# A change to a kernel

A Trainium2 kernel in raw Bass. Each change is traced through the code before it is run; then its result is given, and at the end why.

## The inputs

From the reference program:

~~~python
kernel_name = 'mk_conv_preact_d4_conv_nchw64_r2_b1ac08'
~~~

The reference program's inputs, by name, type and shape:

~~~text
x: float32 [32, 32, 56, 56]
L0_conv_W: float32 [56, 56]
L1_conv_spatial_weight: float32 [25]
L2_conv_w: float32 [1, 1, 3]
L3_conv_temperature: float32 [4, 1, 1]
L3_conv_w_qkv: float32 [160, 32]
L3_conv_w_dw3: float32 [160, 1, 3, 3]
L3_conv_w_dw5: float32 [160, 1, 5, 5]
L3_conv_w_dw7: float32 [160, 1, 7, 7]
L3_conv_w_fuse: float32 [160, 480]
L3_conv_b_fuse: float32 [160]
L3_conv_w_proj: float32 [32, 32]
~~~

## The kernel

This version passes the check below. Parts that the changes do not touch are left out, as marked.

~~~python
from contextlib import ExitStack
from itertools import chain
import numpy as np
import concourse.bass as bass
from concourse import mybir
B, C, H, W = 32, 32, 56, 56
N = H * W
P = 128
TB = P // C
T = B // TB
CS = C // 2
UB = P // CS
# ... lines 13 to 20 left out
NF = 4
SEG = N // NF
TC = 112
NM = SEG // TC
EPS_GN = 1e-5
NWD = 5
NP = 4
ARENA = 48400
def network(n):
    stages, p = [], 1
    while p < n:
        k = p
        while k >= 1:
            pieces, full = [], n // (2 * p)
            rem, base = n - full * 2 * p, full * 2 * p
# ... lines 36 to 56 left out
def pair_views(buf, piece, unit):
    base, nb, sb, j0, ng, sg, w, d = piece
# ... lines 59 to 72 left out
def packed_view(buf, at, piece, unit):
    _, nb, sb, _, ng, sg, w, _ = piece
    r = buf[:, at * unit:(at + size(piece)) * unit]
    if sg == 0:
        return r if sb == 0 else r.rearrange("p (b k) -> p b k", b=nb)
    if sb == 0:
        return r.rearrange("p (g k) -> p g k", g=ng)
    return r.rearrange("p (b g k) -> p b g k", b=nb, g=ng)
def placed(stages):
    out, at = [], 0
    for pieces in stages:
        rows, here = [], 0
        for piece in pieces:
# ... lines 86 to 90 left out
def in_lots(stages):
    out = []
    for rows in stages:
        first, second = [], []
        for piece, at in rows:
            base, nb, sb, j0, ng, sg, w, d = piece
# ... lines 97 to 100 left out
            elif sb == 0 and base == 0:
                if sg == 0:
                    second.append((piece, at))
                else:
                    most = 512 // w
                    first.append(((base, nb, sb, j0, most, sg, w, d), at))
                    if ng > most:
                        second.append(((base, nb, sb, j0 + most * sg, ng - most, sg, w, d), at + most * w))
            elif base >= BIG:
                second.append((piece, at))
            else:
                most = BIG // sb
                first.append(((base, min(nb, most), sb, j0, ng, sg, w, d), at))
                if nb > most:
                    second.append(((base + most * sb, nb - most, sb, j0, ng, sg, w, d), at + most * ng * w))
        out.append((first, second))
    return out
def touched(lot):
    base = set()
    for (at, nb, sb, j0, ng, sg, w, d), _ in lot:
        for b in range(nb):
            for g in range(ng):
                for i in range(w):
                    low = at + b * sb + j0 + g * sg + i
                    base |= {low, low + d}
    return base
BIG = 2048
ROW_NET, ROW_PAIRS = placed(network(N))
ROW_LOTS = in_lots([rows for _, rows, _ in ROW_NET])
LAST_LEVEL = next(q for q, (_, rows, _) in enumerate(ROW_NET) if rows[0][0][7] == BIG)
# ... lines 131 to 134 left out
for q, (first, second) in enumerate(ROW_LOTS):
    assert sum(size(x) for x, _ in first + second) == ROW_NET[q][2]
# ... lines 137 to 139 left out
IMG_NET, IMG_PAIRS = placed(network(H))
TMP = max(max(n for _, _, n in ROW_NET), W * max(n for _, _, n in IMG_NET))
# ... lines 142 to 144 left out
def program(nc, x, wdct_t, keep, ident_in, same_batch, same_head, shifts, sw, gate_w, temp,
            wqkv, dw3, dw5, dw7, fuse_t, bias_in, proj_t, out):
    f32, u8 = mybir.dt.float32, mybir.dt.uint8
    ALU, ACT, AX = mybir.AluOpType, mybir.ActivationFunctionType, mybir.AxisListType
    ctx = ExitStack()
    with ctx:
# ... lines 151 to 161 left out
        row_masks = nc.dram_tensor("row_masks", (T, P, ROW_PAIRS), u8).ap()
        img_masks = nc.dram_tensor("img_masks", (U * 2, P, IMG_PAIRS * W), u8).ap()
# ... lines 164 to 168 left out
        xpad_u = xpad.rearrange("(u b c) n -> u b c n", b=UB, c=C)
        def sb(name, shape, dt=f32):
            return ctx.enter_context(nc.sbuf_tensor(name, shape, dt))
        arena = sb("arena", [P, ARENA])
        masks = sb("masks", [P, 4, TMP], u8)
        ident = sb("ident", [P, P])
        head1 = sb("head1", [P, P])
# ... lines 176 to 181 stand in the diff
        stats = sb("stats", [P, 7, 6])
        psum = ctx.enter_context(nc.psum_tensor("psum", [P, 8, 512], f32))
        def take(state, cols):
            at = state[0]
            state[0] += cols
            assert state[0] <= ARENA, state
            return arena[:, at:at + cols]
        sems = {}
        early = ctx.enter_context(ExitStack())
        def sem(name, scope=ctx):
            if name not in sems:
                sems[name] = scope.enter_context(nc.semaphore(name))
            return sems[name]
        round_done = sem("round_done")
        go = {n: sem("go_" + n) for n in ("pe", "act", "dve", "pool")}
        def end_round(eng, name):
            eng.drain().then_inc(round_done, 1)
            eng.wait_ge(go[name], 1)
            eng.sem_clear(go[name])
        def close_round(sp, used, names=("pe", "act", "dve", "pool")):
# ... lines 202 to 213 left out
        s_const, s_rows, s_imgw, s_img, s_ydct = (sem(n, early) for n in (
            "s_const", "s_rows", "s_imgw", "s_img", "s_ydct"))
        s_chain, s_sq_in, s_sq_out = sem("s_chain", early), sem("s_sq_in", early), sem("s_sq_out", early)
        s_dct1, s_dct1c, s_dct2, s_dct2c = (sem(n, early) for n in ("s_dct1", "s_dct1c", "s_dct2", "s_dct2c"))
        s_taps, s_wmm, s_wcp = sem("s_taps", early), sem("s_wmm", early), sem("s_wcp", early)
        s_zero, s_norm = sem("s_zero", early), sem("s_norm", early)
        setup_sems = [s_const, s_rows, s_imgw, s_img, s_ydct, s_chain, s_sq_in, s_sq_out,
                      s_dct1, s_dct1c, s_dct2, s_dct2c, s_taps, s_wmm, s_wcp, s_zero, s_norm]
        st = [0]
# ... lines 223 to 235 left out
        keep_sb = masks[:, 0, 0:2 * 8 * W].rearrange("p (c i j) -> p c i j", c=2, i=8)
# ... lines 237 to 243 left out
        def setup_sync(sp):
            for dst, src in ((ident[:, :], ident_in), (ones4, same_batch), (head1[:, :], same_head), (wdct[0:H, :], wdct_t),
# ... lines 246 to 248 left out
            for g, (c0, cn) in enumerate(parts):
# ... lines 250 to 254 left out
            for g, (c0, cn) in enumerate(parts):
# ... lines 256 to 273 left out
        def setup_vector(dve):
# ... lines 275 to 285 left out
            link(last)
            link(nc.vector.bn_aggr(small[0:NI, 0:2], stats[0:NI].rearrange("p a b -> p (a b)")))
            nc.vector.tensor_scalar_add(small[0:NI, 2:3], small[0:NI, 1:2], EPS_GN).then_inc(s_sq_in, 1)
            dve.wait_ge(s_sq_out, 1)
            link(nc.vector.reciprocal(small[0:NI, 4:5], small[0:NI, 3:4]))
            newton(link, small[0:NI, 4:5], small[0:NI, 2:3], small[0:NI, 5:6])
# ... lines 292 to 297 stand in the diff
                nc.vector.tensor_scalar_mul(diag[:, k, :], ident[:, :], swc[:, k:k + 1])
            link(nc.vector.tensor_scalar_mul(convm[:, :], shf[:, 0, :], gwc[:, 0:1]))
            for j in (1, 2):
                link(nc.vector.scalar_tensor_tensor(out=convm[:, :], in0=shf[:, j, :], scalar=gwc[:, j:j + 1],
                                                    in1=convm[:, :], op0=ALU.mult, op1=ALU.add))
            for size_, col, j in ((7, 34, 2), (5, 9, 1), (3, 0, 0)):
                edge = (7 - size_) // 2
                for g, (_, cn) in enumerate(parts):
# ... lines 306 to 324 left out
            for i in range(8):
                dve.wait_ge(s_dct2, i + 1)
                nc.vector.copy_predicated(yimg[0:H, 8 * i:8 * i + 8, :], keep_sb[0:H, i // 4, :, :],
                                          psum[0:H, 4 + i % 4, 0:448].rearrange("p (i j) -> p i j", j=W)).then_inc(s_dct2c, 1)
        def setup_scalar(act):
            act.wait_ge(s_sq_in, 1)
            nc.scalar.activation(small[0:NI, 3:4], small[0:NI, 2:3], ACT.Sqrt).then_inc(s_sq_out, 1)
            for i in range(8):
                act.wait_ge(s_dct1, i + 1)
                nc.scalar.activation(imgt[0:H, 8 * i:8 * i + 8, :],
                                     psum[0:H, i % 4, 0:448].rearrange("p (i j) -> p i j", j=W), ACT.Copy).then_inc(s_dct1c, 1)
            for g in range(NG):
                act.wait_ge(s_wmm, g + 1)
                nc.scalar.activation(wt[:, g, :], psum[:, g % 4, 0:O], ACT.Copy).then_inc(s_wcp, 1)
        def setup_tensor(pe):
            pe.wait_ge(s_const, 16 * CONSTS)
            pe.wait_ge(s_img, 32)
            for i in range(8):
                if i >= 4:
                    pe.wait_ge(s_dct1c, i - 3)
                for a in range(8):
                    last = nc.tensor.matmul(psum[0:H, i % 4, a * W:(a + 1) * W], imgs[0:H, 8 * i + a, :],
                                            wdct[0:H, :], start=True, stop=True)
                last.then_inc(s_dct1, 1)
            for i in range(8):
# ... lines 350 to 352 left out
                for a in range(8):
                    last = nc.tensor.matmul(psum[0:H, 4 + i % 4, a * W:(a + 1) * W], imgt[0:H, 8 * i + a, :],
# ... lines 355 to 357 left out
            for g in range(NG):
# ... lines 359 to 361 left out
                for j in range(4):
                    dx = 4 * (g % 2) + j
                    if dx < 7:
                        for q, (_, cn) in enumerate(parts):
# ... lines 366 to 370 left out
        a_x, a_y, a_st3, a_stp = sem("a_x", early), sem("a_y", early), sem("a_st3", early), sem("a_stp", early)
        a_ch, a_sqi, a_sqo, a_norm = sem("a_ch", early), sem("a_sqi", early), sem("a_sqo", early), sem("a_norm", early)
        a_sq, a_n2, a_n2e, a_nrm, a_nt = sem("a_sq", early), sem("a_n2", early), sem("a_n2e", early), sem("a_nrm", early), sem("a_nt", early)
        a_wide, a_rt, a_rni, a_sp = sem("a_wide", early), sem("a_rt", early), sem("a_rni", early), sem("a_sp", early)
        a_g0, a_q, a_pr, a_dot, a_s, a_g, a_acc, a_half = (sem(n, early) for n in (
            "a_g0", "a_q", "a_pr", "a_dot", "a_s", "a_g", "a_acc", "a_half"))
        a_yv, a_yc, a_e, a_x3, a_xp = sem("a_yv", early), sem("a_yc", early), sem("a_e", early), sem("a_x3", early), sem("a_xp", early)
        a_sems = [a_x, a_y, a_st3, a_stp, a_ch, a_sqi, a_sqo, a_norm, a_sq, a_n2, a_n2e, a_nrm, a_nt, a_wide, a_rt,
                  a_rni, a_sp, a_g0, a_q, a_pr, a_dot, a_s, a_g, a_acc, a_half, a_yv, a_yc, a_e, a_x3, a_xp]
        st = [a_free]
# ... lines 381 to 404 left out
        a_init_done = sem("a_init")
# ... lines 406 to 445 left out
        def a_end_vector(chain, k):
# ... lines 447 to 466 left out
            chain.normalise(xpi, x).then_inc(a_xp, 1)
            yield
        def a_start_vector(chain, k):
# ... lines 470 to 478 left out
            chain.normalise(xi[k], x).then_inc(a_norm, 1)
# ... lines 480 to 550 left out
        def a_spread_scalar(act):
            for v, out_ in ((nr, wide[0]), (nt, wide[1])):
                nc.scalar.activation(out_, v.unsqueeze(2).to_broadcast([TC, NB * TB, C]), ACT.Copy).then_inc(a_wide, 1)
            for i in range(7):
                act.wait_ge(a_rt, i + 1)
                nc.scalar.activation(rni[:, 8 * i:8 * i + 8, :],
                                     psum[:, i, 0:448].rearrange("p (h w) -> p h w", w=W), ACT.Copy).then_inc(a_rni, 1)
# ... lines 558 to 560 left out
        def a_end_scalar(act):
            a_root_scalar(act, 1)
            act.wait_ge(a_yc, 1)
            nc.scalar.activation(small[:, 13:14], gatep, ACT.Exp, scale=-1.0).then_inc(a_e, 1)
            a_root_scalar(act, 2)
        def a_start_scalar(act, k, norms, taps):
# ... lines 567 to 572 left out
            nc.scalar.activation(n2, n2p, ACT.Copy).then_inc(a_n2e, 1)
# ... lines 574 to 648 left out
        def a_round_vector(dve, k, ends, starts):
            steps = Chain(dve)
            def beside():
# ... lines 652 to 666 left out
        b_in, b_out, b_mst = sem("b_in"), sem("b_out"), [sem(f"b_mst{i}") for i in range(4)]
        b_cp, b_mk, b_hi, b_xp = sem("b_cp"), sem("b_mk"), sem("b_hi"), sem("b_xp")
        b_sems = [*b_mst, b_cp, b_mk, b_hi, b_xp]
        st = [0]
# ... lines 671 to 683 left out
        def b_sync(sp, u, beside, more):
            count = [0] * 4
            for d in range(2):
                for s, (at, _, n) in enumerate(IMG_NET):
                    q = d * SI + s
                    sp.wait_ge(b_mk, q + 1)
                    sp.dma_start(img_masks[2 * u + d, :, at * W:(at + n) * W], masks[:, q % 4, 0:n * W]).then_inc(b_mst[q % 4], 16)
# ... lines 691 to 724 left out
        def b_scalar(act, beside):
            act.wait_ge(b_in, 16 * UB)
            nc.scalar.activation(img3(bk[0]), bini, ACT.Copy).then_inc(b_cp, 1)
            for d in range(2):
                if d == 1:
                    act.wait_ge(b_hi, SI)
                    act.wait_ge(b_cp, SI + 1)
                    nc.scalar.activation(img3(bk[0]), turned(bk[SI % 2]), ACT.Copy).then_inc(b_cp, 1)
# ... lines 733 to 750 left out
            nc.scalar.activation(bxi, turned(bk[SI % 2]), ACT.Copy).then_inc(b_xp, 1)
# ... lines 752 to 772 left out
        st = [0]
# ... lines 774 to 778 left out
        vtmp = take(st, TMP)
        WS_AT = st[0]
        SLOTS = 4
        SR = len(ROW_NET)
        def word(b, w):
            return pay[b].rearrange("p (n w) -> p n w", w=NP)[:, :, w]
        c_in, c_mm, c_ev = [sem("c_in0"), sem("c_in1")], sem("c_mm"), sem("c_ev")
# ... lines 786 to 790 left out
        st = [WS_AT]
        cx = [[take(st, CSPAN).rearrange("p (h w) -> p h w", w=WP) for _ in range(TB)] for _ in range(2)]
        xpad_tb = xpad.rearrange("(t b c) n -> t b c n", b=TB, c=C)
        def c_sync(sp, t, chunks, pace):
# ... lines 795 to 802 left out
            for i in range(2, len(chunks)):
                for _ in range(NWD * pace):
# ... lines 805 to 807 left out
        def c_tensor(pe, chunks):
            n = 0
            for i in range(len(chunks)):
                pe.wait_ge(c_in[i % 2], 16 * 4 * TB * (i // 2 + 1))
                for w in range(NWD):
                    if n >= C_BANKS:
                        pe.wait_ge(c_ev, n + 1 - C_BANKS)
                    for g in range(NG):
                        y0, x0 = g // 2, 4 * (g % 2)
                        for b in range(TB):
                            last = nc.tensor.matmul(psum[C * b:C * b + C, n % C_BANKS, 0:CROWS * W],
# ... lines 819 to 823 left out
        def c_scalar(act, b, chunks, pace, free=None):
            n = 0
            for _ in range(2 * pace):
# ... lines 827 to 829 left out
            for r in chunks:
                for w in range(NWD):
                    dst = vrow[b] if w == NP else word(b, w)
                    act.wait_ge(c_mm, n + 1)
                    nc.scalar.activation(dst[:, 448 * r:448 * r + 448], psum[:, n % C_BANKS, 0:448],
                                         ACT.Identity, bias=bias[:, w:w + 1]).then_inc(c_ev, 1)
                    n += 1
                    for _ in range(pace):
                        yield
        d_vcp, d_vlo, d_vhi, d_mk = sem("d_vcp"), sem("d_vlo"), sem("d_vhi"), sem("d_mk")
        d_cp, d_lo, d_hi = ([sem(f"d_{n}{k}") for k in range(2)] for n in ("cp", "lo", "hi"))
        d_mst = [sem(f"d_mst{i}") for i in range(4)]
        d_sems = [d_vcp, d_vlo, d_vhi, d_mk, *d_cp, *d_lo, *d_hi, *d_mst]
# ... lines 843 to 854 stand in the diff
            here = LOT_AT[q >= LAST_LEVEL][k]
            for piece, at in ROW_LOTS[q][k]:
                yield piece, at, here
                here += size(piece)
        def wide_mask(q, piece, at):
            n = size(piece)
            return pmask.bitcast(mybir.dt.uint32)[:, at:at + n].unsqueeze(2).to_broadcast([P, n, NP])
        def d_sync(sp, t, beside, slots=SLOTS):
            count = [0] * 4
            for q, (at, _, n) in enumerate(ROW_NET):
                sp.wait_ge(d_mcp, q + 1)
                sp.dma_start(row_masks[t, :, at:at + n], masks[:, q % 4, 0:n]).then_inc(d_mst[q % 4], 16)
                count[q % 4] += 1
                if q:
                    for _ in range(slots):
                        next(beside, None)
            for _ in beside:
                pass
            for i in range(4):
                sp.wait_ge(d_mst[i], 16 * count[i])
        def d_scalar(act, b, beside, slots=SLOTS):
            def keep_v(q):
                if q:
                    act.wait_ge(d_vhi, q)
                for piece, at in ROW_NET[q][1]:
                    last = nc.scalar.activation(packed_view(vtmp, at, piece, 1), pair_views(vrow[b], piece, 1)[0],
                                                ACT.Copy)
                last.then_inc(d_vcp, 1)
            def keep_pay(q, k):
# ... lines 884 to 887 left out
                for piece, _, here in lot_rows(q, k):
                    last = nc.scalar.activation(packed_view(ptmp, here, piece, NP), pair_views(pay[b], piece, NP)[0],
                                                ACT.Copy)
# ... lines 891 to 893 left out
            for s in range(SR):
                mask_copy(act, s)
                keep_pay(s, 1)
                if s + 1 < SR:
                    keep_v(s + 1)
                    keep_pay(s + 1, 0)
                for _ in range(slots):
                    next(beside, None)
            for _ in beside:
                pass
        def d_vector(dve, b, beside, slots=SLOTS):
            def compare(q):
# ... lines 906 to 909 left out
                for piece, at in ROW_NET[q][1]:
                    last = nc.vector.tensor_tensor(packed_view(pmask, at, piece, 1),
                                                   packed_view(vtmp, at, piece, 1), pair_views(vrow[b], piece, 1)[1],
                                                   ALU.is_gt)
                last.then_inc(d_mk, 1)
            def lower_v(q):
                for piece, at in ROW_NET[q][1]:
                    lo, hi = pair_views(vrow[b], piece, 1)
                    last = nc.vector.tensor_tensor(lo, packed_view(vtmp, at, piece, 1), hi, ALU.min)
# ... lines 919 to 925 left out
            def lower(q, k):
                dve.wait_ge(d_cp[k], q + 1)
                if k == 0:
                    dve.wait_ge(d_mcp, q + 1)
# ... lines 930 to 955 left out
        s_pos, s_pay = sem("s_pos"), sem("s_pay")
        p_st, p_ix, p_gat, p_out, p_done = ([sem(f"p_st{x}") for x in range(NX)], [sem(f"p_ix{k}") for k in range(2)], [sem(f"p_gat{k}") for k in range(2)],
                                            [sem(f"p_out{k}") for k in range(2)], sem("p_done"))
# ... lines 959 to 962 left out
        st = [WS_AT + 8448]
# ... lines 964 to 998 left out
        def s_vector(dve, x):
            dve.wait_ge(s_pos, 1)
            for q in range(SR):
# ... lines 1002 to 1020 left out
                dve.wait_ge(d_mcp, q + 1)
# ... lines 1022 to 1032 left out
            dve.wait_ge(d_hi[0], SR)
# ... lines 1034 to 1067 left out
        E_ROOT, E_RECIP, E_SCALE, E_TR, E_SEG, E_SEGS, E_OUT, E_NEXT = 8, 14, 16, 24, 8, 40, 76, 68
        E_LAST = E_NEXT + E_OUT + 12
        E_NAMES = ("ssq", "rt", "rn", "sc", "tr", "trc", "a", "am", "ex", "p", "o", "oc", "st", "ch")
        es = {n: sem("e_" + n) for n in E_NAMES}
        e_sems = list(es.values())
        hs = {n: sem("h_" + n) for n in E_NAMES}
        h_ld = sem("h_ld")
        h_sems = [*hs.values(), h_ld]
        st = [WS_AT]
# ... lines 1077 to 1083 left out
        K_GROUPS = [[divmod(4 * i + j, NM) for j in range(4)] for i in range(NM)]
        Q_GROUPS = [(0, 1, 2, 3), (4, 5, 6)]
        TRS = len(K_GROUPS) + NF * len(Q_GROUPS) + NF
# ... lines 1087 to 1097 left out
        class Pace:
            def __init__(self):
                self.at = 0
            def to(self, slot):
                while self.at < slot:
                    self.at += 1
                    yield
        def padded(steps, slots):
            at = 0
            for _ in steps:
                at += 1
                yield
            assert at <= slots
            for _ in range(slots - at):
                yield
# ... lines 1113 to 1122 left out
        E_SLOTS = E_LAST + 4
        def e_sync(sp, t, e=es):
            pace = Pace()
# ... lines 1126 to 1129 left out
        def e_scalar(act, b, e=es):
            pace = Pace()
            def keys(a, g):
                n = TRS * a + g
                act.wait_ge(e["tr"], n + 1)
                nc.scalar.activation(ekt[0:TC, 4 * g:4 * g + 4, :],
                                     psum[0:TC, n % 2, 0:512].rearrange("p (a m) -> p a m", m=P),
                                     ACT.Copy).then_inc(e["trc"], 1)
            def queries(a, f, g):
                n = TRS * a + Q_AT[f] + g
                act.wait_ge(e["tr"], n + 1)
                if g == 0 and NF * a + f >= 2:
                    act.wait_ge(e["a"], NF * a + f - 1)
                m = Q_GROUPS[g]
                nc.scalar.activation(eqt[f % 2][0:TC, m[0]:m[-1] + 1, :],
                                     psum[0:TC, n % 2, 0:P * len(m)].rearrange("p (a m) -> p a m", m=P),
                                     ACT.Copy).then_inc(e["trc"], 1)
            def weights(a, f):
# ... lines 1148 to 1151 left out
                nc.scalar.activation(ept[:, 4 * f:4 * f + 4, :],
                                     psum[:, n % 2, :].rearrange("p (a m) -> p a m", m=P),
                                     ACT.Copy).then_inc(e["trc"], 1)
            for a in range(2):
                base = E_NEXT * a
                for n in range(2 * NF):
# ... lines 1158 to 1161 left out
                    if n or a:
                        act.wait_ge(e["ssq"], 2 * NF * a + n)
# ... lines 1164 to 1166 left out
                act.wait_ge(e["ssq"], 2 * NF * (a + 1))
                nc.scalar.activation(rt_c, ss_c, ACT.Sqrt).then_inc(e["rt"], 1)
                if a:
                    for n in range(8):
                        yield from pace.to(base + E_ROOT + n)
                        act.wait_ge(e["o"], n + 1)
                        nc.scalar.activation(out1_segment(b, True, n // 2)[:, 392 * (n % 2):392 * (n % 2) + 392],
                                             psum[:, 2 + n % 2, 0:392], ACT.Copy).then_inc(e["oc"], 1)
                for n in range(2 * NF):
                    yield from pace.to(base + E_SCALE + n)
                    i, f = 1 - n // NF, n % NF
# ... lines 1178 to 1180 left out
                    ins = nc.scalar.activation(v, v, ACT.Copy, scale=rn_c[:, n:n + 1])
                    if f == NF - 1:
                        ins.then_inc(e["sc"], 1)
                for g in range(len(K_GROUPS)):
                    yield from pace.to(base + E_TR + g)
                    keys(a, g)
                for f in range(2):
                    for g in range(2):
                        yield from pace.to(base + E_TR + len(K_GROUPS) + 2 * f + g)
                        queries(a, f, g)
                for f in range(NF):
                    n = NF * a + f
                    yield from pace.to(base + E_SEGS + E_SEG * f)
# ... lines 1194 to 1196 left out
                    nc.scalar.activation(eam[n % 2], eam[n % 2], ACT.Exp, scale=tempc[:, 0:1]).then_inc(e["ex"], 1)
                    if f + 2 < NF:
                        for g in range(2):
                            yield from pace.to(base + E_SEGS + E_SEG * f + 1 + g)
                            queries(a, f + 2, g)
            yield from pace.to(E_NEXT + E_SEGS + E_SEG * NF)
            weights(1, NF - 1)
            yield from pace.to(E_LAST + 4)
        def e_vector(dve, b, e=es):
            pace = Pace()
            done = [0]
            def link(ins):
                done[0] += 1
                ins.then_inc(e["ch"], 1)
                dve.wait_ge(e["ch"], done[0])
            for a in range(2):
                base = E_NEXT * a
                yield from pace.to(base + E_RECIP)
                dve.wait_ge(e["rt"], a + 1)
                link(nc.vector.tensor_scalar_max(rt_c, rt_c, 1e-12))
                link(nc.vector.reciprocal(rn_c, rt_c))
                newton(link, rn_c, ss_c, sp_c)
                nc.vector.tensor_scalar_min(rn_c, rn_c, 1e12).then_inc(e["rn"], 1)
                for f in range(NF):
                    n = NF * a + f
                    w = eam[n % 2]
                    yield from pace.to(base + E_SEGS + E_SEG * f)
                    dve.wait_ge(e["a"], n + 1)
                    if n >= 2:
                        dve.wait_ge(e["tr"], TRS * ((n - 2) // NF) + P_AT[(n - 2) % NF] + 1)
                    w3 = w.rearrange("p (a m) -> p a m", m=P)
                    nc.vector.tensor_tensor(w3, psum[:, 2 + n % 2, :].rearrange("p (a m) -> p a m", m=P), heads,
                                            ALU.mult).then_inc(e["am"], 1)
                    yield from pace.to(base + E_SEGS + E_SEG * f + E_SEG - 2)
                    dve.wait_ge(e["ex"], n + 1)
                    link(nc.vector.tensor_tensor(w3, w3, heads, ALU.mult))
                    link(nc.vector.tensor_reduce(small[:, 48:49], w, AX.X, ALU.add))
                    link(nc.vector.tensor_scalar_add(small[:, 49:50], small[:, 48:49], 1.0))
                    link(nc.vector.reciprocal(small[:, 50:51], small[:, 49:50]))
                    nc.vector.tensor_scalar_mul(w, w, small[:, 50:51]).then_inc(e["p"], 1)
            dve.wait_ge(e["oc"], 8)
            for n in range(8):
                yield from pace.to(E_NEXT + E_OUT + n)
                dve.wait_ge(e["o"], 9 + n)
                f, h = n // 2, n % 2
                nc.vector.tensor_tensor(segment(eo, False, f)[:, 392 * h:392 * h + 392], psum[:, 2 + n % 2, 0:392],
                                        out1_segment(b, False, f)[:, 392 * h:392 * h + 392],
# ... lines 1244 to 1249 stand in the diff
                    n = count[0]
                    if n >= 2:
                        pe.wait_ge(e["trc"], n - 1)
                    for j, (f, m) in enumerate(blocks):
                        last = nc.tensor.transpose(psum[0:TC, n % 2, P * j:P * j + P],
# ... lines 1255 to 1263 stand in the diff
                    if n >= 2:
                        pe.wait_ge(e["am"], n - 1)
                    for m in range(NM):
# ... lines 1267 to 1285 stand in the diff
                    pe.wait_ge(e["trc"], m - 1)
                    for g in range(NF):
                        last = nc.tensor.transpose(psum[:, m % 2, P * g:P * g + P],
# ... lines 1289 to 1297 stand in the diff
                        last = nc.tensor.matmul(psum[:, 2 + n % 2, 0:392], ept[:, 4 * f + g, :],
# ... lines 1299 to 1304 stand in the diff
        f_cp = [sem("f_cp0"), sem("f_cp1")]
        f_lo = [sem("f_lo0"), sem("f_lo1")]
        f_hi = [sem("f_hi0"), sem("f_hi1")]
        f_x, f_add, f_turn = sem("f_x"), sem("f_add"), sem("f_turn")
        f_sems = [*f_cp, *f_lo, *f_hi, f_x, f_add, f_turn]
        st = [NWD * N + NP * (N + LOT_TMP)]
        more_masks = take(st, TMP).bitcast(u8).rearrange("p (i n) -> p i n", i=4)
        fm = [[masks[:, 2 * w, :], masks[:, 2 * w + 1, :], more_masks[:, 2 * w, :], more_masks[:, 2 * w + 1, :]]
# ... lines 1313 to 1332 left out
        def back_scalar(act, net, unit, bufs, tmps, ready, q0=0):
            for i, (_, rows, _) in enumerate(reversed(net)):
                q = q0 + i
                for w in range(2):
# ... lines 1337 to 1340 left out
                    for piece, at in rows:
                        last = nc.scalar.activation(packed_view(tmps[w], at, piece, unit),
                                                    pair_views(bufs[w], piece, unit)[0], ACT.Copy)
                    last.then_inc(f_cp[w], 1)
        def back_vector(dve, net, unit, bufs, tmps, q0=0):
            for i, (_, rows, _) in enumerate(reversed(net)):
                q = q0 + i
                for w in range(2):
                    dve.wait_ge(f_cp[w], q + 1)
                    dve.wait_ge(f_mld[w][q % 4], 16 * (q // 4 + 1))
                    for piece, at in rows:
                        lo, hi = pair_views(bufs[w], piece, unit)
                        last = nc.vector.copy_predicated(lo, packed_view(fm[w][q % 4], at, piece, unit), hi)
                    last.then_inc(f_lo[w], 1)
                for w in range(2):
                    dve.wait_ge(f_lo[w], q + 1)
                    for piece, at in rows:
                        lo, hi = pair_views(bufs[w], piece, unit)
                        last = nc.vector.copy_predicated(hi, packed_view(fm[w][q % 4], at, piece, unit),
                                                         packed_view(tmps[w], at, piece, unit))
                    last.then_inc(f_hi[w], 1)
# ... lines 1362 to 1368 stand in the diff
        u_x3 = [*uws, vrow[1]]
# ... lines 1370 to 1380 stand in the diff
        def tile_of(w):
            return uw.rearrange("p (n w) -> p n w", w=NP)[:, :, w]
        def u_first_sync(sp):
            pace = Pace()
            for w in range(NP):
                if w >= 2:
                    yield from pace.to(8 + 12 * w)
                    sp.wait_ge(u_in, w - 1)
                sp.dma_start(uws[w % 2], prod_t[U_TILES[0][w]]).then_inc(u_ld[w], 16)
        def u_first_scalar(act):
            pace = Pace()
            for w in range(NP):
                yield from pace.to(14 + 12 * w)
                act.wait_ge(u_ld[w], 16)
                nc.scalar.activation(tile_of(w), uws[w % 2], ACT.Copy).then_inc(u_in, 1)
# ... lines 1396 to 1405 stand in the diff
                    for _ in beside:
                        pass
                    for w in range(3):
                        sp.dma_start(u_x3[w], x3_t[U_TILES[r][w]]).then_inc(u_x[w], 16)
                    if r == 0:
                        for w in range(NP):
                            sp.dma_start(u_late[w], prod_t[U_TILES[1][w]]).then_inc(u_ld[w], 16)
                    else:
                        g_load(sp, 0)
            for w in range(NP):
                sp.wait_ge(u_ev, 7 * (w + 1))
                for b in range(TB):
                    sp.dma_start(rd_t[U_TILES[r][w], b, 0:CS], u_pr[w % 2][C * b:C * b + CS, :]).then_inc(u_rst[w % 2], 16)
                sp.wait_ge(u_add, 7 * (w + 1))
                for b in range(TB):
                    sp.dma_start(out_t[U_TILES[r][w], b, CS:C], u_x3[w % 3][C * b + CS:C * b + C, :]).then_inc(u_ost, 16)
                if w == 0:
                    sp.wait_ge(u_ost, 16 * TB)
                    sp.dma_start(u_x3[0], x3_t[U_TILES[r][3]]).then_inc(u_x[0], 16)
            for i in range(2):
                sp.wait_ge(u_rst[i], 16 * 2 * TB)
            sp.wait_ge(u_ost, 16 * NP * TB)
            if r == 0:
# ... lines 1429 to 1441 stand in the diff
                    act.wait_ge(u_hi[k], i)
                    if q == LAST_LEVEL - 1 or k == 0:
                        act.wait_ge(u_hi[1 - k], i)
                for piece, _, here in lot_rows(q, k):
# ... lines 1446 to 1466 stand in the diff
            for _ in beside:
                pass
            for n in range(7 * NP):
                w, i = n // 7, n % 7
                act.wait_ge(u_mm, n + 1)
                if w >= 2 and i == 0:
                    act.wait_ge(u_rst[w % 2], 16 * TB)
# ... lines 1474 to 1485 stand in the diff
                        last = nc.vector.copy_predicated(lo, mask, hi)
                return last
            for i in range(SR):
                dve.wait_ge(u_mk, i + 1)
                for k in (1, 0):
                    dve.wait_ge(u_cp[k], i + 1)
                    move(i, k, 0).then_inc(u_lo[k], 1)
                    next(beside, None)
                    dve.wait_ge(u_lo[k], i + 1)
                    move(i, k, 1).then_inc(u_hi[k], 1)
                    next(beside, None)
                for _ in range(4, slots):
                    next(beside, None)
            for _ in beside:
                pass
            for n in range(7 * NP):
                w, i = n // 7, n % 7
                if i == 0:
                    dve.wait_ge(u_x[w % 3], 16 * (w // 3 + 1))
                dve.wait_ge(u_ev, n + 1)
# ... lines 1506 to 1512 stand in the diff
                w, i = n // 7, n % 7
                if n >= 8:
                    pe.wait_ge(u_ev, n - 7)
                nc.tensor.matmul(psum[:, n % 8, 0:448], projm[:, :], tile_of(w)[:, 448 * i:448 * i + 448],
                                 start=True, stop=True).then_inc(u_mm, 1)
        g_ld = [sem("g_ld0"), sem("g_ld1")]
        st = [0]
        gin = [take(st, N) for _ in range(2)]
        gx = [take(st, N) for _ in range(2)]
        st = [NWD * N]
        gw = [[take(st, N) for _ in range(2)] for _ in range(2)]
        gtmp = [take(st, TMP) for _ in range(2)]
# ... lines 1525 to 1538 left out
        def g_sync(sp, r, more):
            for q, _ in enumerate(back_masks(sp, g_order(r))):
# ... lines 1541 to 1558 left out
        def g_scalar(act):
            for w in range(2):
                act.wait_ge(g_ld[w], 16 * UB)
                nc.scalar.activation(img3(gw[0][w]), turned(gin[w]), ACT.Copy).then_inc(f_turn, 1)
            back_scalar(act, IMG_NET, W, gw[0], gtmp, lambda a, w: a.wait_ge(f_turn, w + 1))
            for w in range(2):
                act.wait_ge(f_hi[w], SI)
                nc.scalar.activation(img3(gw[1][w]), turned(gw[0][w]), ACT.Copy).then_inc(f_turn, 1)
# ... lines 1567 to 1581 left out
        def _(sp):
# ... lines 1583 to 1615 left out
            close_round(sp, e_sems + h_sems + u_sems + [*p_st, p_done], LONG)
            sp.sem_inc(go["pool"], 1)
            u_sync(sp, 1, iter(()))
            close_round(sp, u_sems)
# ... lines 1620 to 1649 left out
        def _(act):
# ... lines 1651 to 1662 left out
            b_scalar(act, iter(()))
# ... lines 1664 to 1667 left out
            s_scalar(act, 0, c_scalar(act, 1, CHUNKS, SLOTS))
            end_round(act, "act")
            s_scalar(act, 1, c_scalar(act, 0, CHUNKS, SLOTS, p_st[0]))
            end_round(act, "act")
            d_scalar(act, 0, c_scalar(act, 1, CHUNKS, SLOTS, p_st[1]))
            end_round(act, "act")
            with act.Fori(0, (T - 4) // 2):
                for k in range(2):
                    d_scalar(act, 1 - k, chain(e_scalar(act, k), c_scalar(act, k, CHUNKS, SLOTS)))
                    end_round(act, "act")
            d_scalar(act, 1, chain(padded(e_scalar(act, 0), E_SLOTS + 8), h_load_scalar(act),
                                   padded(e_scalar(act, 0, hs), E_SLOTS), u_first_scalar(act)), 5)
            end_round(act, "act")
            u_scalar(act, 0, chain(padded(e_scalar(act, 1), E_SLOTS + 8), h_load_scalar(act), e_scalar(act, 1, hs)), 5)
            end_round(act, "act")
            u_scalar(act, 1, iter(()))
# ... lines 1684 to 1688 left out
        def _(dve):
# ... lines 1690 to 1693 left out
            for _ in a_start_vector(Chain(dve), 0):
                pass
# ... lines 1696 to 1701 left out
            for _ in a_end_vector(Chain(dve), (T - 1) % 2):
                pass
# ... lines 1704 to 1708 left out
                s_vector(dve, x)
                end_round(dve, "dve")
            d_vector(dve, 0, iter(()))
            end_round(dve, "dve")
            with dve.Fori(0, (T - 4) // 2):
                for k in range(2):
                    d_vector(dve, 1 - k, e_vector(dve, k))
# ... lines 1716 to 1724 stand in the diff
                end_round(dve, "dve")
        @block.tensor
        def _(pe):
            setup_tensor(pe)
            end_round(pe, "pe")
            end_round(pe, "pe")
            for part in range(4):
# ... lines 1732 to 1739 left out
            end_round(pe, "pe")
            end_round(pe, "pe")
            for u in range(1, U):
                c_tensor(pe, C_FIRST[u])
                end_round(pe, "pe")
            for _ in range(3):
                c_tensor(pe, CHUNKS)
# ... lines 1747 to 1763 stand in the diff
def kernel(**inputs):
    import concourse.bacc as _bacc
    from concourse.bass_utils import run_bass_kernel_spmd as _run
    f = {k: np.asarray(v) for k, v in inputs.items()}
    rows = np.arange(P)
    xs = np.bitwise_xor(np.arange(H), 2).astype(np.float64)
    dist = np.sqrt(xs[:, None] + xs[None, :])
# ... lines 1771 to 1802 left out
~~~

## The check

Each version is built for the chip and then run in the instruction-level simulator with its race detector on. The run must end, and the outputs must be finite and agree with the reference within bounds. A version can fail by a data race, a semaphore race, a deadlock, NaN or inf, wrong values, a read of memory that it has not written, or a refusal by the build. The simulator fills memory that was never written with NaN and refuses most reads of bytes that still belong to an earlier tile.

## Change 1, to the kernel above

~~~diff
--- before.py
+++ after.py
@@ -176,6 +176,7 @@
         convm = sb("convm", [P, P])
         wt = sb("wt", [P, NG, O])
         projm = sb("projm", [P, P])
+        weigh = sb("weigh", [P, NP, P], mybir.dt.bfloat16)
         bias = sb("bias", [P, NWD])
         tempc = sb("tempc", [P, 1])
         small = sb("small", [P, 64])
@@ -292,6 +293,8 @@
             nc.vector.tensor_scalar(rows2[0:NI, :], rows2[0:NI, :], small[0:NI, 0:1], small[0:NI, 4:5],
                                     ALU.subtract, ALU.mult).then_inc(s_norm, 1)
             dve.wait_ge(s_const, 16 * CONSTS)
+            for w in range(NP):
+                nc.vector.tensor_scalar_mul(weigh[:, w, :], ident[:, :], float(2 ** max(1, 8 * w)))
             nc.vector.tensor_copy(masks[0:H, 0, 0:2 * 8 * W], keep_f[0:H])
             link(nc.vector.tensor_scalar_mul(swc, swc, 0.5))
             for k in range(25):
@@ -843,12 +846,13 @@
         pmask = psum[:, 4:8, :].rearrange("p k n -> p (k n)")
         d_mcp = sem("d_mcp")
         d_sems.append(d_mcp)
+        ONE8 = 0x38
         def mask_copy(act, q):
             act.wait_ge(d_mk, q + 1)
             if q >= 4:
                 act.wait_ge(d_mst[q % 4], 16 * (q // 4))
             n = ROW_NET[q][2]
-            nc.scalar.activation(masks[:, q % 4, 0:n], pmask[:, 0:n], ACT.Copy).then_inc(d_mcp, 1)
+            nc.scalar.activation(masks[:, q % 4, 0:n], pmask[:, 0:n], ACT.Copy, scale=float(ONE8)).then_inc(d_mcp, 1)
         def bits(at, piece):
             return packed_view(pmask.bitcast(mybir.dt.uint32), at, piece, 1)
         def lot_rows(q, k):
@@ -1244,6 +1248,7 @@
                                         ALU.mult).then_inc(e["oc"], 1)
         def e_tensor(pe, b, e=es):
             kt = ekt.rearrange("p (f m) c -> p f m c", m=NM)
+            pace = Pace()
             for a in range(2):
                 count = [TRS * a]
                 def turn(i, blocks):
@@ -1255,9 +1260,6 @@
                                                    pay_segment(b, a, i, f)[:, TC * m:TC * m + TC], ident[:, :])
                     last.then_inc(e["tr"], 1)
                     count[0] += 1
-                def queries(f):
-                    for ms in Q_GROUPS:
-                        turn(0, [(f, m) for m in ms])
                 def scores(f):
                     n = NF * a + f
                     pe.wait_ge(e["trc"], TRS * a + Q_AT[f] + 2)
@@ -1267,19 +1269,29 @@
                         last = nc.tensor.matmul(psum[:, 2 + n % 2, :], eqt[f % 2][0:TC, m, :],
                                                 kt[0:TC, :, m, :], start=(m == 0), stop=(m == NM - 1))
                     last.then_inc(e["a"], 1)
-                pe.wait_ge(e["sc"], 2 * a + 1)
-                for blocks in K_GROUPS:
+                base = E_NEXT * a
+                for g, blocks in enumerate(K_GROUPS):
+                    yield from pace.to(base + E_TR + g - 3)
+                    if g == 0:
+                        pe.wait_ge(e["sc"], 2 * a + 1)
                     turn(1, blocks)
-                pe.wait_ge(e["sc"], 2 * a + 2)
-                queries(0)
-                queries(1)
+                for f in range(2):
+                    for g, ms in enumerate(Q_GROUPS):
+                        yield from pace.to(base + E_TR + len(K_GROUPS) + 2 * f + g - 3)
+                        if f == 0 and g == 0:
+                            pe.wait_ge(e["sc"], 2 * a + 2)
+                        turn(0, [(f, m) for m in ms])
+                yield from pace.to(base + E_SEGS - 4)
                 scores(0)
                 for f in range(NF):
                     n = NF * a + f
+                    yield from pace.to(base + E_SEGS + E_SEG * f - 1)
                     if f + 1 < NF:
                         scores(f + 1)
                     if f + 2 < NF:
-                        queries(f + 2)
+                        for ms in Q_GROUPS:
+                            turn(0, [(f + 2, m) for m in ms])
+                    yield from pace.to(base + E_SEGS + E_SEG * (f + 1) - 1)
                     pe.wait_ge(e["p"], n + 1)
                     m = count[0]
                     assert m == TRS * a + P_AT[f]
@@ -1289,9 +1301,11 @@
                                                    eam[n % 2][:, P * g:P * g + P], ident[:, :])
                     last.then_inc(e["tr"], 1)
                     count[0] += 1
-                pe.wait_ge(e["trc"], TRS * (a + 1))
                 for n in range(8):
                     f, h = n // 2, n % 2
+                    yield from pace.to(base + E_SEGS + E_SEG * NF + 1 + n)
+                    if n == 0:
+                        pe.wait_ge(e["trc"], TRS * (a + 1))
                     if 8 * a + n >= 2:
                         pe.wait_ge(e["oc"], 8 * a + n - 1)
                     for g in range(NF):
@@ -1299,6 +1313,7 @@
                                                 segment(vrow[b], a == 0, g)[:, 392 * h:392 * h + 392],
                                                 start=(g == 0), stop=(g == NF - 1))
                     last.then_inc(e["o"], 1)
+            yield from pace.to(E_LAST - 2)
             pe.wait_ge(e["oc"], 16)
         f_st = [sem("f_st0"), sem("f_st1")]
         f_mld = [[sem(f"f_mld{w}{i}") for i in range(4)] for w in range(2)]
@@ -1362,7 +1377,9 @@
         st = [NWD * N]
         uw = take(st, NP * N)
         utmp = take(st, NP * LOT_TMP)
-        um = [take(st, TMP).bitcast(u8) for _ in range(3)]
+        raw = [masks, take(st, TMP).bitcast(u8).rearrange("p (w n) -> p w n", w=NP)]
+        um = [take(st, TMP) for _ in range(2)]
+        WEAVE = psum[:, 4:8, :].rearrange("p k n -> p (k n)")
         assert st[0] <= WS_AT
         uws = [arena[:, WS_AT + N * i:WS_AT + N * (i + 1)] for i in range(2)]
         u_late = [pay[1][:, N * w:N * (w + 1)] for w in range(NP)]
@@ -1370,11 +1387,11 @@
         u_pr = [utmp[:, 0:N], utmp[:, N:2 * N]]
         u_ld, u_in = [sem(f"u_ld{w}") for w in range(NP)], sem("u_in")
         u_first_sems = [*u_ld, u_in]
-        u_raw, u_mk = sem("u_raw"), sem("u_mk")
+        u_raw, u_wv, u_mk = [sem("u_raw0"), sem("u_raw1")], sem("u_wv"), sem("u_mk")
         u_cp, u_lo, u_hi = ([sem(f"u_{n}{k}") for k in range(2)] for n in ("cp", "lo", "hi"))
         u_mm, u_ev, u_add = sem("u_mm"), sem("u_ev"), sem("u_add")
         u_x, u_rst, u_ost = [sem(f"u_x{i}") for i in range(3)], [sem(f"u_rst{i}") for i in range(2)], sem("u_ost")
-        u_sems = [*u_ld, u_in, u_raw, u_mk, *u_cp, *u_lo, *u_hi, u_mm, u_ev, u_add, *u_x, *u_rst, u_ost]
+        u_sems = [*u_ld, u_in, *u_raw, u_wv, u_mk, *u_cp, *u_lo, *u_hi, u_mm, u_ev, u_add, *u_x, *u_rst, u_ost]
         U_TILES = [[0, 1, 2, 3], [4, 5, 6, 7]]
         rd_t = rd.rearrange("(t b c) n -> t b c n", b=TB, c=C)
         out_t = out.rearrange("(t b c) n -> t b c n", b=TB, c=C)
@@ -1396,10 +1413,10 @@
         def u_sync(sp, r, beside, slots=SLOTS, late=60):
             for i in range(SR):
                 at, _, n = ROW_NET[SR - 1 - i]
-                if i:
-                    sp.wait_ge(u_mk, i)
+                if i >= 2:
+                    sp.wait_ge(u_wv, i - 1)
                 for w in range(NP):
-                    sp.dma_start(masks[:, w, 0:n], row_masks[U_TILES[r][w], :, at:at + n]).then_inc(u_raw, 16)
+                    sp.dma_start(raw[i % 2][:, w, 0:n], row_masks[U_TILES[r][w], :, at:at + n]).then_inc(u_raw[i % 2], 16)
                 for _ in range(slots):
                     next(beside, None)
                 if i == late:
@@ -1429,13 +1446,13 @@
                 for w in range(NP):
                     sp.wait_ge(u_ld[w], 16)
         def u_scalar(act, r, beside, slots=SLOTS):
-            def braid(i):
-                act.wait_ge(u_raw, 16 * NP * (i + 1))
-                if i >= 3:
-                    act.wait_ge(u_hi[0], i - 2)
+            def words(i):
+                act.wait_ge(u_wv, i + 1)
+                if i >= 2:
+                    act.wait_ge(u_hi[0], i - 1)
+                    act.wait_ge(u_hi[1], i - 1)
                 n = ROW_NET[SR - 1 - i][2]
-                nc.scalar.activation(um[i % 3][:, 0:NP * n].rearrange("p (n w) -> p w n", w=NP), masks[:, :, 0:n],
-                                     ACT.Copy).then_inc(u_mk, 1)
+                nc.scalar.activation(um[i % 2][:, 0:n].bitcast(mybir.dt.int32), WEAVE[:, 0:n], ACT.Copy).then_inc(u_mk, 1)
             def keep(i, k):
                 q = SR - 1 - i
                 if i:
@@ -1446,21 +1463,13 @@
                     last = nc.scalar.activation(packed_view(utmp, here, piece, NP), pair_views(uw, piece, NP)[0],
                                                 ACT.Copy)
                 last.then_inc(u_cp[k], 1)
-            braid(0)
-            if r:
-                for w in range(NP):
-                    last = nc.scalar.activation(tile_of(w), u_late[w], ACT.Copy)
-                last.then_inc(u_in, 1)
-                act.wait_ge(u_in, 1)
+            words(0)
             keep(0, 1)
             keep(0, 0)
-            braid(1)
             for i in range(SR):
                 if i + 1 < SR:
+                    words(i + 1)
                     keep(i + 1, 1)
-                if i + 2 < SR:
-                    braid(i + 2)
-                if i + 1 < SR:
                     keep(i + 1, 0)
                 for _ in range(slots):
                     next(beside, None)
@@ -1474,12 +1483,12 @@
                     act.wait_ge(u_add, 7 * (w - 1))
                 nc.scalar.activation(u_pr[w % 2][:, 448 * i:448 * i + 448], psum[:, n % 8, 0:448],
                                      ACT.Copy).then_inc(u_ev, 1)
-        def u_vector(dve, beside, slots=SLOTS):
+        def u_vector(dve, r, beside, slots=SLOTS):
             def move(i, k, side):
                 q = SR - 1 - i
                 for piece, at, here in lot_rows(q, k):
                     lo, hi = pair_views(uw, piece, NP)
-                    mask = packed_view(um[i % 3], at, piece, NP)
+                    mask = packed_view(um[i % 2].bitcast(u8), at, piece, NP)
                     if side:
                         last = nc.vector.copy_predicated(hi, mask, packed_view(utmp, here, piece, NP))
                     else:
@@ -1506,7 +1515,30 @@
                 c = slice(448 * i, 448 * i + 448)
                 nc.vector.tensor_tensor(u_x3[w % 3][:, c], u_x3[w % 3][:, c], u_pr[w % 2][:, c],
                                         ALU.add).then_inc(u_add, 1)
-        def u_tensor(pe):
+                if r == 0 and i == 6:
+                    dve.wait_ge(u_ld[w], 16)
+                    dve.wait_ge(u_mm, 7 * (w + 1))
+                    nc.vector.tensor_copy(tile_of(w), u_late[w])
+        def u_tensor(pe, r, beside, slots=SLOTS):
+            def weave(i):
+                pe.wait_ge(u_raw[i % 2], 16 * NP * (i // 2 + 1))
+                if i:
+                    pe.wait_ge(u_mk, i)
+                n = ROW_NET[SR - 1 - i][2]
+                for c in range(0, n, 512):
+                    for w in range(NP):
+                        last = nc.tensor.matmul(WEAVE[:, c:min(c + 512, n)], weigh[:, w, :],
+                                                raw[i % 2][:, w, c:min(c + 512, n)].bitcast(mybir.dt.float8e4),
+                                                start=(w == 0), stop=(w == NP - 1))
+                last.then_inc(u_wv, 1)
+            weave(0)
+            for i in range(SR):
+                if i + 1 < SR:
+                    weave(i + 1)
+                for _ in range(slots):
+                    next(beside, None)
+            for _ in beside:
+                pass
             pe.wait_ge(u_hi[0], SR)
             pe.wait_ge(u_hi[1], SR)
             for n in range(7 * NP):
@@ -1716,9 +1748,9 @@
                     end_round(dve, "dve")
             d_vector(dve, 1, chain(padded(e_vector(dve, 0), E_SLOTS + 8), e_vector(dve, 0, hs)), 5)
             end_round(dve, "dve")
-            u_vector(dve, chain(padded(e_vector(dve, 1), E_SLOTS + 8), e_vector(dve, 1, hs)), 5)
+            u_vector(dve, 0, chain(padded(e_vector(dve, 1), E_SLOTS + 8), e_vector(dve, 1, hs)), 5)
             end_round(dve, "dve")
-            u_vector(dve, iter(()))
+            u_vector(dve, 1, iter(()))
             end_round(dve, "dve")
             with dve.Fori(0, GR):
                 g_vector(dve)
@@ -1747,17 +1779,16 @@
                 end_round(pe, "pe")
             with pe.Fori(0, (T - 4) // 2):
                 for k in range(2):
-                    e_tensor(pe, k)
+                    for _ in e_tensor(pe, k):
+                        pass
                     c_tensor(pe, CHUNKS)
                     end_round(pe, "pe")
-            for b in range(2):
-                e_tensor(pe, b)
-                e_tensor(pe, b, hs)
-                if b == 0:
-                    end_round(pe, "pe")
-            u_tensor(pe)
+            for _ in chain(e_tensor(pe, 0), e_tensor(pe, 0, hs)):
+                pass
             end_round(pe, "pe")
-            u_tensor(pe)
+            u_tensor(pe, 0, chain(padded(e_tensor(pe, 1), E_SLOTS + 8), e_tensor(pe, 1, hs)), 5)
+            end_round(pe, "pe")
+            u_tensor(pe, 1, iter(()))
             end_round(pe, "pe")
             with pe.Fori(0, GR):
                 end_round(pe, "pe")
~~~

### Trace

1. The hunks, in order.
- `weigh`: new SBUF tensor [P, 4, 128] bf16.
- `setup_vector`: writes `weigh[:, w, :]` from `ident` after the `s_const` wait.
- `mask_copy`: now scales by 0x38 = 56, so `masks` and `row_masks` hold 56 instead of 1.
- `e_tensor`: becomes a generator with `Pace` slots; banks 0-3, waits on `sc`, `trc`, `am`, `p`, `oc`.
- u buffers: `raw` = `masks` plus one arena block, two `um` blocks, `WEAVE` = banks 4-7. Semaphores `u_raw0/1` and `u_wv` join `u_sems`.
- `u_sync`: loads `raw[i % 2]`, throttled by `u_wv`.
- `u_scalar`: `words` replaces `braid`; the `u_late` copy goes.
- `u_vector`: `um[i % 2]`, and in round 0 copies `u_late` to `tile_of(w)`.
- `u_tensor`: gains `weave(i)` and interleaves `beside`.
- Callers: `e_tensor` is drained directly in d rounds, and in the first u round it runs beside `u_tensor` with slots 5.

2. Are the woven numbers right? 0x38 as float8e4 is sign 0, exponent 7, mantissa 0, which is 1.0. The diagonals are 2^1, 2^8, 2^16 and 2^24. The largest sum, 2^24 + 2^16 + 2^8 + 2, spans bits 24 to 1, which is 24 significant bits, so fp32 PSUM holds it exactly. As int32 its bytes are 2, 1, 1, 1; each byte is nonzero exactly where its mask is set. That is why `max(1, 8 * w)` is there. Arithmetic closes. Some writers of `row_masks` in the s rounds are left out; those printed go through `mask_copy`.

3. Operands. Stationary is bf16 and moving is fp8; neither is fp32, and the Trainium skill does not say that the two narrow dtypes must match. Output is at most 512 fp32 columns, one bank, with `start` on w = 0 and `stop` on w = 3, so each bank's group is closed before the next opens. ACT reads `WEAVE` and writes int32 to SBUF, which is allowed.

4. Space. Before: three `um` blocks of TMP words. After: one `raw` block and two `um` blocks, the same three. `weigh` adds 4·128·2 = 1024 bytes per partition. ARENA is 193600 bytes; `masks` at 4·TMP bytes and the left-out lines keep a total from being formed, but growth is small.

5. Buffer reuse in the weave. `u_sync` at i = 2 waits `u_wv >= 1`, so `weave(0)` has read `raw[0]` before the reload. `weave(2)` waits `u_raw[0] >= 128`, both loads of that parity complete; only one lot per parity is in flight, so the full-count rule for DMA semaphores holds. `weave(i)` waits `u_mk >= i`, so `words(i-1)` has read banks 4-7. `words(i)` waits both `u_hi >= i-1`, so stage i-2 has finished with `um[i % 2]`. No race appears here.

6. The moved `u_late` copy. At i = 6 of tile w, DVE waits `u_ld[w] >= 16` and `u_mm >= 7 * (w + 1)`, so the source has landed and all seven matmuls over `tile_of(w)` are complete. Other tiles' words are interleaved but disjoint. `end_round` drains before round 1 reads them. This closes.

7. Does the in-order interleaving on PE and ACT have a cycle? Slot numbering first. `Pace.to(s)` starting from 0 yields s times, so code at slot s runs in the next() numbered s from zero; `padded` and `chain` pass steps one for one. In PE's loop trip i, `weave(i + 1)` comes first, then five nexts, slots 5i to 5i+4. In ACT's loop trip i, `words(i + 1)` and both `keep(i + 1, ...)` come first, then slots 5i to 5i+4.

8. First keys, a = 0, base 0, E_TR = 24. PE transposes group g at `base + E_TR + g - 3` = 21 + g. ACT runs `keys(a, g)` at 24 + g. `turn` carries `if n >= 2: pe.wait_ge(e["trc"], n - 1)`. With n = g:
- g = 0, slot 21: needs `sc >= 1`, set by ACT at slot 16 + 3 = 19, trip 3. Closed.
- g = 1, slot 22: no `trc` wait.
- g = 2, slot 23, PE trip 4: needs `trc >= 1`, from `keys(0, 0)` at ACT slot 24, trip 4. ACT reaches trip 4's slots after `words(5)`, which needs `weave(5)`, issued at the head of PE trip 4. Closed.
- g = 3, slot 24, still PE trip 4: needs `trc >= 2`, from `keys(0, 1)` at ACT slot 25, the first slot of ACT trip 5.

9. Following g = 3. Before slot 25, ACT trip 5 must execute `words(6)`, whose first line is `act.wait_ge(u_wv, i + 1)`, so `u_wv >= 7`. The seventh increment is the last matmul of `weave(6)`. PE issues `weave(6)` at the head of its trip 5, after all five nexts of trip 4, slot 24 included. PE stands in slot 24 on `trc >= 2`. So PE waits for ACT's `keys(0, 1)`, ACT waits for PE's `weave(6)`, and neither queue can pass its head wait.

10. Could another increment fill `trc`? Only `keys`, `queries` and `weights` increment it in the printed code; the queries start at slot 31 and the weights come later still. `keys(0, 0)` gives 1. Stale counts from the preceding d round would help, but `close_round(sp, e_sems + h_sems + ...)` and the counts starting afresh at `TRS * a` point to cleared values. Could PE pull `weave(6)` ahead? The engine's reorder only lifts weight loads; by the Trainium skill's tensor-engine page matmuls stay in program order, and a semaphore wait blocks the queue in any case.

11. Does the same occur in the d rounds? There PE drains `e_tensor` without slots and has no weave between its steps, and ACT's d stages depend on no PE work tied to a trip. It first bites in `u_tensor(pe, 0, ..., 5)`. Before this change `u_tensor` ran after all of `e_tensor`, and ACT's `braid` needed only DMA and DVE, so no PE edge existed.

12. Weighing. The value, reuse and copy paths close. The mixed-dtype matmul is a lesser build doubt. The cycle in step 9 depends on fixed program order and is met on every schedule, in the first u round at trip 4 on PE and trip 5 on ACT. The forecast is a deadlock: the simulator should stop with PE at `trc >= 2` and ACT at `u_wv >= 7`.

Verdict before the run: it deadlocks (chance of passing: 6 in 100).

### Result

The version deadlocked.

~~~text
DeadlockException: Deadlock detected!
simulate(): machine quiescent with 13 timeline(s) still parked — deadlock:
  Core 0: PE waits for ACT, ACT waits for PE.
  The program has branches, so an instruction said to be still to come may never run.
  Core 0: PE is stuck at I-62682 (Matmult, kernel.py:1259): e_trc (Sem198) is 1 and must be >= 2. ACT I-31753 (Activation, kernel.py:1139) would add 1, but comes 5 instructions after I-31745, where ACT is stuck; 36 more instructions would add to it.
  Core 0: ACT is stuck at I-31745 (EventSemaphore, just before kernel.py:1455): u_wv (Sem248) is 6 and must be >= 7. PE I-62699 (Matmult, kernel.py:1530) would add 1, but comes 16 instructions after I-62682, where PE is stuck; 149 more instructions would add to it.
  Core 0: SP is stuck at I-4162 (DMACopy, kernel.py:1419): u_wv (Sem248) is 6 and must be >= 7. PE I-62699 (Matmult, kernel.py:1530) would add 1, but comes 16 instructions after I-62682, where PE is stuck; 149 more instructions would add to it.
  Core 0: PL is stuck at I-25118 (ISA, kernel.py:1677): go_pool (Sem104) is 0 and must be >= 1. SP I-4636 (EventSemaphore, just before kernel.py:1419) would add 1, but comes 389 instructions after I-4162, where SP is st
~~~

## Trying a fix

Step 9 found it: PE at `e_trc` 1 of 2, ACT at `u_wv` 6 of 7. PE's slot must not precede the awaited ACT slot. The output matmuls lead by one slot too, and likely the later queries; all three places move later, since ACT tolerates a later PE slot.

~~~diff
--- before.py
+++ after.py
@@ -1272,5 +1272,5 @@
                 base = E_NEXT * a
                 for g, blocks in enumerate(K_GROUPS):
-                    yield from pace.to(base + E_TR + g - 3)
+                    yield from pace.to(base + E_TR + g - 1)
                     if g == 0:
                         pe.wait_ge(e["sc"], 2 * a + 1)
@@ -1278,5 +1278,5 @@
                 for f in range(2):
                     for g, ms in enumerate(Q_GROUPS):
-                        yield from pace.to(base + E_TR + len(K_GROUPS) + 2 * f + g - 3)
+                        yield from pace.to(base + E_TR + len(K_GROUPS) + 2 * f + g - 1)
                         if f == 0 and g == 0:
                             pe.wait_ge(e["sc"], 2 * a + 2)
@@ -1290,4 +1290,5 @@
                         scores(f + 1)
                     if f + 2 < NF:
+                        yield from pace.to(base + E_SEGS + E_SEG * f + 1)
                         for ms in Q_GROUPS:
                             turn(0, [(f + 2, m) for m in ms])
@@ -1304,5 +1305,5 @@
                 for n in range(8):
                     f, h = n // 2, n % 2
-                    yield from pace.to(base + E_SEGS + E_SEG * NF + 1 + n)
+                    yield from pace.to(base + E_SEGS + E_SEG * NF + 3 + n)
                     if n == 0:
                         pe.wait_ge(e["trc"], TRS * (a + 1))
~~~

Key group g now runs at PE slot 23 + g and waits for ACT slot 22 + g; output n runs at 75 + n and waits for 74 + n, before its reader at 76 + n. The last output slot, 150, stays below 154. Left-out slots in `h_load_scalar` and the left-out `late` argument of `u_sync` could still close a cycle, and the woven masks have not yet been checked for values. A pass is more likely than not. Chance of passing: 77 in 100.

The patched version passed the check.

The run confirms that the first u round no longer locks and that the woven masks give right values; the patched version was not run on a chip. The patch cures the fault and shortens PE's lead over the ACT slots that read its results: from three slots to one for the keys, the first queries and the outputs of the pass a = 0.

"PE's slot must not precede the awaited ACT slot" is too strict: the same trip suffices. Four places change, not "three places": the first queries move as well. The later-queries hunk rests on a guess at left-out lines. No hunk ran alone.

## Why change 1 failed

Rule, from the code: an ACT slot that PE waits on must lie in no later trip than PE's own, because ACT's trip i opens with `words(i + 1)`, which needs `weave(i + 1)` at the head of PE's trip i. Before the change `e_tensor` ran with no `weave` between its steps, and `braid` needed no PE work.

A chip would hang too: the cycle is in program order and real semaphores, and the tensor-engine page lifts only LDWEIGHTS.

The trace in hindsight. The forecast was right. Steps 8 and 9 decided it. Recounting 38 increments (19 per pass over `a`) less the one made and the next leaves the message's 36.

One false step. Step 10 offers "`close_round(sp, e_sems + h_sems + ...)`" as evidence about the d round, but that line precedes `u_sync(sp, 1, iter(()))`, so it ends the first u round. Cleared counts were thus a guess there; `e_trc` at 1 settles it. Step 11 rests partly on left-out lines of `keep_pay`. Step 3's doubt on mixed dtypes is settled for the build and simulator by the patched version, not for a chip.

The trace stopped at the first crossing. The first queries had one as well (old slot 29 needed slot 30), and so had the output matmuls (a = 0, n = 6: old slot 79 needed slot 80). Both follow from the printed lines, and neither was run alone.

To carry over. When a generator's steps are interleaved by slot with a second in-order stream on two engines, map every cross-engine wait to trips on both sides and check that the slot waited on never lies in a trip whose head needs later work of the waiting engine.
